# A change to a kernel

A Trainium2 kernel in raw Bass. Each change is traced through the code before it is run; then its result is given, and at the end why.

## The inputs

The reference program's inputs, by name, type and shape:

~~~text
L0_attn_x: float32 [1, 2048, 128]
L0_attn_Wq: float32 [128, 128]
L0_attn_bq: float32 [128]
L0_attn_Wk: float32 [128, 128]
L0_attn_bk: float32 [128]
L0_attn_Wv: float32 [128, 128]
L0_attn_bv: float32 [128]
L0_attn_Wo: float32 [128, 128]
L0_attn_bo: float32 [128]
L0_attn_U: float32 [8, 8]
L0_attn_V: float32 [8, 8]
L0_ffn_Wqkv: float32 [6, 128, 3072]
L0_ffn_q_scale: float32 [6, 64]
L0_ffn_k_scale: float32 [6, 64]
L0_ffn_Wo: float32 [6, 1024, 128]
L0_ffn_ln_g: float32 [6, 128]
L0_ffn_ln_b: float32 [6, 128]
L0_ffn_W1: float32 [6, 128, 682]
L0_ffn_b1: float32 [6, 682]
L0_ffn_W2: float32 [6, 341, 128]
L0_ffn_b2: float32 [6, 128]
~~~

## The kernel

This version passes the check below. Parts that the changes do not touch are left out, as marked.

~~~python
from contextlib import ExitStack
import numpy as np
import concourse.bass as bass
from concourse import mybir
F32 = mybir.dt.float32
BF16 = mybir.dt.bfloat16
F32R = mybir.dt.float32r
ALU = mybir.AluOpType
ACT = mybir.ActivationFunctionType
AX = mybir.AxisListType
P = 128
T = 2048
NT = T // P
CH = 512
NC = T // CH
# ... lines 16 to 19 left out
MAXROW = len(PAIRS) * HD
STACK = 64
VC = 32
DEPTH = 6
DH = 64
INNER = H * DH
WIN = 32
NP = H // 2
FF = int(P * 4 * 2 / 3)
FM = -(-FF // P)
FL = FF - (FM - 1) * P
NEG = -1.0e30
def tables():
# ... lines 33 to 36 left out
    base = (half.astype(np.float64) + 0.4 * DH) / (1.4 * DH)
    base = np.concatenate([base, base])
    local = (np.arange(T) % P - P // 2) / (WIN // 2)
    scale = base[None, :] ** local[:, None]
# ... lines 41 to 43 left out
    rot = np.stack([8.0 * lay(cos * scale), 8.0 * lay(sin * scale), lay(cos / scale), lay(sin / scale)], 1)
    carry = np.tile(base ** (P / (WIN // 2)), 2)[:, None]
# ... lines 46 to 49 left out
    ident = np.eye(P)
    f = lambda a: np.ascontiguousarray(a, dtype=np.float32)
    return {"rot": f(rot), "carry": f(carry), "mask": f(mask), "ident": f(ident)}
# ... lines 53 to 58 stand in the diff
EVERY = 5
CUTS = [(n, layer, slice(c, c + width)) for n, width, total in (("Wqkv", CH, 3 * INNER), ("W1", FF, 2 * FF))
        for layer in range(DEPTH) for c in range(0, total, width)]
V_BANKS = (5, 6, 7, 4)
SCALE = 1.0 / float(np.sqrt(np.float32(HD)))
SEMS = ("ld_id ld_tab ld_x0 ld_x1 ld_w ld_bd const zeroA idb lnA sqA rA_arg rA_ln rA_exp rA_fix fold_mm fold xT_mm xT skew z_mm z_hi z_rest z_mid z_sub z_low "
        "v_mm va ld_stack0 ld_stack1 ld_stack2 ld_stack3 sc_mm sc_max nm_max nm_T nm_part ld_max0 ld_max1 pr_mm E_out0 E_out1 E_out2 pv o_ev "
        "ld_o0 ld_o1 ld_cut cut st_cut "
        "ld_wqkv0 ld_wqkv1 ld_wqkv2 ld_wo ld_mask mask zeroB ld_gains0 ld_gains1 ld_w1 ld_w2 ld_cols0 ld_cols1 ld_rot0 ld_rot1 "
        "q_out k_out v_out qT_out0 qT_out1 kT_out0 kT_out1 oT_out y_out mean_out var_out up_out0 up_out1 up_out2 down_out att_out fin_out "
        "x_hi x_lo proj0 proj1 proj2 sq0 sq1 ss0 ss1 rB_arg rB_ln rB_exp rB_sq rB_t rB_f rB_r "
        "rt rotq_c rotq_s rotq q_scaled rotk_c rotk_s rotk k_scaled turn00 turn01 turn10 turn11 k_kept "
        "score_mm sm_max smexp sm_sum sm_rec pnorm pT shift0 shift1 moved0 moved1 pv_mm y_mm "
        "mean_mm lnsq var_mm rL_ln rL_exp rL_sq rL_fix rL_x ln_x xl_hi xl_gain xl_lo up_mm0 up_mm1 up_mm2 gelu0 gelu1 gelu2 down_mm "
        "ld_sums sums_rec st_sums ld_att att_norm att_mm ld_x_c fin_sum fin_T st_out").split()
class Waiter:
    def __init__(self, e):
        self.e, self.top = e, {}
    def wait_ge(self, sem, count):
        if count > self.top.get(sem.name, 0):
            self.e.wait_ge(sem, count)
# ... lines 80 to 94 stand in the diff
         "score": ((0, 1), (0, 1)), "mean": ((7,), (7,)), "var": ((4,), (4,)),
         "up0": ((4, 5), (4, 5)), "up1": ((2, 3), (2, 3)), "up2": ((6, 7), (6, 7)),
         "down": ((6,), (6,)), "att": ((7,), (5,)), "finish": ((7,), (7,))}
OUT = {"q": "q_out", "k": "k_out", "v": "v_out", "q_turn0": "qT_out0", "q_turn1": "qT_out1", "k_turn0": "kT_out0", "k_turn1": "kT_out1",
       "values": "oT_out", "output": "y_out", "score": "smexp",
       "mean": "mean_out", "var": "var_out", "up0": "up_out0", "up1": "up_out1", "up2": "up_out2", "down": "down_out", "att": "att_out",
       "finish": "fin_out"}
def bank_users():
    users, last = {}, {}
    def take(stage, unit):
        if unit is not None:
            of = BANKS[stage][unit % 2]
            users[stage, unit] = [last[b] for b in of if b in last]
            last.update({b: (stage, unit) for b in of})
    for u in range(FIRST, LAST):
        take("score", tile(u - 3))
        take("finish", late(u - 12))
        take("q", tile(u - 1))
        take("values", tile(u - 5))
        take("k", tile(u - 1))
        take("output", tile(u - 5))
# ... lines 116 to 130 stand in the diff
    for u in range(H * NT + AHEAD):
        for c in range(NC):
            if u >= AHEAD:
# ... lines 134 to 139 left out
def memory(nc, ctx, d):
# ... lines 141 to 144 left out
    m.x_rows = d["x"].rearrange("a (i p) d -> p (a i) d", p=P)
    def sb(c, n, shape, dt=F32):
        return c.enter_context(nc.sbuf_tensor(n, shape, dt))
    def ps(c, n, shape, dt=F32):
        return c.enter_context(nc.psum_tensor(n, shape, dt))
    m.stream = [sb(ctx, f"stream{i}", [P, T + 1]) for i in range(2)]
# ... lines 151 to 153 left out
    m.ones = sb(ctx, "ones", [P, P])
    m.carry = sb(ctx, "carry", [P, 1])
    m.mask_bf = sb(ctx, "mask_bf", [P, 2, NP, 2 * WIN], BF16)
    with ExitStack() as a:
# ... lines 158 to 180 left out
        m.E_ps = [ps(a, f"E_ps{i}", [P, CH]) for i in range(3)]
        m.O_ps = ps(a, "O_ps", [P, CH])
        m.banks = [m.S_ps[0][:, 0, :], m.S_ps[0][:, 1, :], m.S_ps[1][:, 0, :], m.S_ps[1][:, 1, :], m.E_ps[0][:, :],
                   m.E_ps[1][:, :], m.E_ps[2][:, :], m.O_ps[:, :]]
    with ExitStack() as b:
        m.w_1 = sb(b, "w_1", [P, 2, 2 * FF], F32R)
        m.rot = [sb(b, f"rot{i}", [P, 4, DH]) for i in range(2)]
        m.x_cut = [sb(b, f"x_cut{i}", [P, 2, P], F32R) for i in range(2)]
        m.w_2, m.b_1, m.cols = sb(b, "w_2", [P, FM, P]), [sb(b, f"b_1{i}", [P, 2, FM]) for i in range(2)], [
            sb(b, f"cols{i}", [P, 3]) for i in range(2)]
# ... lines 191 to 204 left out
        m.mxB = sb(b, "mxB", [P, 3, H])
        m.o_T = sb(b, "o_T", [P, NP, P])
        m.xl, m.xl_cut = sb(b, "xl", [P, CH]), sb(b, "xl_cut", [P, 2, CH], F32R)
        m.lnb, m.lnv, m.lnr = sb(b, "lnb", [P, CH]), sb(b, "lnv", [P, CH]), sb(b, "lnr", [P, CH])
        m.hid = sb(b, "hid", [P, FM, CH])
        m.gel = [sb(b, f"gel{i}", [P, CH]) for i in range(2)]
        m.x_c = sb(b, "x_c", [P, CH // P, P])
        m.sums, m.y_part, m.r_part = sb(b, "sums", [P, H * T // P]), sb(b, "y_part", [P, CH]), sb(b, "r_part", [P, CH])
        m.att = sb(b, "att", [P, T])
        m.ps = [ps(b, f"B_ps{i}", [P, 2, CH]) for i in range(4)]
    m.e_turn = exp_turns()
    m.users = bank_users()
    return m
def stack_rows(h, size):
    return slice(64 * (h % 2), 64 * (h % 2) + size)
def rows_of(h):
    return slice(h * HD, (h + 1) * HD)
def place(u):
    layer, i = divmod(u, NT)
    return layer, i, slice(i * P, (i + 1) * P)
def chunk_cols(g, skew=0):
    return slice(g * CH + skew, (g + 1) * CH + skew)
def mlp_width(k):
    return P if k < FM - 1 else FL
# ... lines 229 to 241 left out
class Banks:
    def __init__(self, m, s):
        self.m, self.s = m, s
    def one(self, stage, unit):
        b, = BANKS[stage][unit % 2]
        return self.m.ps[b // 2][:, b % 2, :]
    def two(self, stage, unit):
        return self.m.ps[BANKS[stage][unit % 2][0] // 2][:, :, :]
    def wait_free(self, w, stage, unit):
        for had, n in self.m.users[stage, unit]:
            w.wait_ge(self.s[OUT[had]], n + 1 - (CHUNKS - NC if had == "finish" else 0))
def wait_part_a(w, s):
    w.wait_ge(s["skew"], 2 * NC)
# ... lines 255 to 265 left out
def sync_a(e, w, m, s, d):
# ... lines 267 to 279 left out
    def stack(h):
        sl, base = h // 2 % 2, 64 * (h % 2)
        w.wait_ge(s["pr_mm"], 64 * (h - 3))
        w.wait_ge(s["zeroA"], 11)
        for part, done in enumerate(("z_hi", "z_mid", "z_low")):
# ... lines 285 to 290 left out
    def cut_weights(k):
        if 0 < k <= len(CUTS):
            n, layer, c = CUTS[k - 1]
# ... lines 294 to 296 left out
        if k < len(CUTS):
            n, layer, c = CUTS[k]
# ... lines 299 to 331 left out
def sync_b(e, w, m, s, d, out_rows):
# ... lines 333 to 345 left out
    def load_w1(n):
        for k in range(FM):
            w.wait_ge(s[f"up_mm{k}"], NC * n)
        for k in range(2):
            e.dma_start(m.w_1[:, k, :].bitcast(F32), m.cut_dram["W1"][k, n]).then_inc(s["ld_w1"], 16)
    def load_w2(n):
        w.wait_ge(s["down_mm"], NC * n)
        e.dma_start(m.w_2[:, 0:FM - 1, :], d["W2"][n][0:(FM - 1) * P, :].rearrange("(k p) n -> p k n", p=P)).then_inc(s["ld_w2"], 16)
        e.dma_start(m.w_2[0:FL, FM - 1, :], d["W2"][n][(FM - 1) * P:FF, :]).then_inc(s["ld_w2"], 16)
    def load_cols(n):
        b, cols, b_1, sem = d["b1"][n], m.cols[n % 2], m.b_1[n % 2], s[f"ld_cols{n % 2}"]
        w.wait_ge(s["down_out"], NC * (n - 1))
        for i in range(2):
            for k in range(FM):
                o, r = i * FF + k * P, mlp_width(k)
                e.dma_start(b_1[0:r, i, k:k + 1], b[o:o + r].rearrange("(p o) -> p o", o=1)).then_inc(sem, 16)
        for i, nme in enumerate(("ln_g", "ln_b", "b2")):
            e.dma_start(cols[:, i:i + 1], d[nme][n].rearrange("(p o) -> p o", o=1)).then_inc(sem, 16)
# ... lines 364 to 384 left out
    def load_sums():
        e.dma_start(m.sums[:, :], m.l_dram.rearrange("h (k c) -> (h k) c", k=P // H)).then_inc(s["ld_sums"], 16)
    def store_sums():
        w.wait_ge(s["sums_rec"], 1)
        e.dma_start(m.r_dram.rearrange("h (k c) -> (h k) c", k=P // H), m.sums[:, :]).then_inc(s["st_sums"], 16)
    def load_dense(g):
        w.wait_ge(s["st_sums"], 16)
        w.wait_ge(s["att_norm"], g)
        w.wait_ge(s["att_mm"], g)
        e.dma_start(m.y_part[:, :], m.y_dram[:, chunk_cols(g)]).then_inc(s["ld_att"], 16)
        for h in range(H):
            e.dma_start(m.r_part[rows_of(h), :], m.r_dram[h:h + 1, chunk_cols(g)].to_broadcast([HD, CH])).then_inc(s["ld_att"], 16)
    def load_x(g):
# ... lines 398 to 406 stand in the diff
    load_gains(0)
    load_sums()
    load_w1(0)
    load_w2(0)
    load_cols(0)
    for x in range(min(0, -1), END + 12):
        if 0 < x < END:
            load_rot(x)
        n, i = divmod(x - 0, NT)
        if 0 < n < DEPTH and i == 0:
            load_qkv(n, 0)
        if tile(x - 3) is not None:
            shift_v(x - 3)
        if x == 8:
            store_sums()
# ... lines 422 to 428 stand in the diff
            load_wo(n)
        n, i = divmod(x - 9, NT)
        if 0 < n < DEPTH and i == 0:
            load_w2(n)
        c = late(x - 11)
        if c is not None:
            store_out(c)
        n, i = divmod(x - 0, NT)
        if 0 < n < DEPTH and i == 0:
            load_qkv(n, 1)
        n, i = divmod(x - 7, NT)
        if 0 < n < DEPTH and i == 0:
            load_w1(n)
        n, i = divmod(x - 0, NT)
# ... lines 443 to 445 left out
            move_probs(x - 3)
        n, i = divmod(x, NT)
        if 0 <= n < DEPTH - 1 and i == NT // 2:
# ... lines 449 to 455 stand in the diff
        w.wait_ge(s["const"], 1 + i)
        e.memset(m.stream[i][64:P, 0:1], 0.0).then_inc(s["const"], 1)
    w.wait_ge(s["const"], 3)
    e.memset(m.bdV[:, :], 0.0).then_inc(s["zeroA"], 1)
    e.memset(m.bdU[:, :], 0.0).then_inc(s["zeroA"], 1)
    for h in range(4):
        rows = slice(64 * (h % 2) + 32, 64 * (h % 2) + STACK)
        w.wait_ge(s["zeroA"], 2 * h + 2)
        e.memset(m.QS[h // 2][rows, :], 0.0).then_inc(s["zeroA"], 1)
        w.wait_ge(s["zeroA"], 2 * h + 3)
        e.memset(m.KS[h // 2][rows, :], 1.0).then_inc(s["zeroA"], 1)
    w.wait_ge(s["zeroA"], 10)
    e.memset(m.va[:, :, :, :], 1.0).then_inc(s["zeroA"], 1)
    for g in range(NC):
        w.wait_ge(s["xT"], g + 1)
        w.wait_ge(s["zeroA"], 11)
        w.wait_ge(s["skew"], 2 * g)
        e.tensor_copy(m.stream[0][0:64, chunk_cols(g)], m.xn_T[0:64, chunk_cols(g)]).then_inc(s["skew"], 1)
        w.wait_ge(s["skew"], 2 * g + 1)
        e.tensor_copy(m.stream[0][64:P, chunk_cols(g, 1)], m.xn_T[64:P, chunk_cols(g)]).then_inc(s["skew"], 1)
    w.wait_ge(s["skew"], 2 * NC)
    for k, (n, layer, c) in enumerate(CUTS):
# ... lines 478 to 483 left out
        e.tensor_tensor(lo, raw, hi, ALU.subtract).then_inc(s["cut"], 1)
def gpsimd_b(e, w, m, s):
    view = lambda a: a.rearrange("p (h d) -> p h d", h=H)
    def low_x(u):
        if u is None:
            return
        layer, i, c = place(u)
        w.wait_ge(s["x_hi"], u + 1)
        e.tensor_tensor(m.x_cut[u % 2][:, 1, :], m.stream[0][:, c], m.x_cut[u % 2][:, 0, :], ALU.subtract).then_inc(s["x_lo"], 1)
    def scale_probs(u):
# ... lines 494 to 497 left out
        e.tensor_tensor(pb[:, :, :, :], pb[:, :, :, :],
                        m.mxB[:, 2, :].unsqueeze(1).unsqueeze(3).to_broadcast([P, 2, H, WIN]), ALU.mult).then_inc(s["pnorm"], 1)
    def rotary(u):
        if u is None:
            return
        layer, st = u // NT, u % 2
# ... lines 504 to 562 left out
def scalar_a(e, w, m, s, d):
# ... lines 564 to 579 left out
    def high_part(i, g):
        n = "qk"[i]
        w.wait_ge(s["z_mm"], NC * i + g + 1)
        e.activation(m.zp[n][:, 0, chunk_cols(g)], m.banks[(5 + NC * i + g) % 8], ACT.Identity,
                     bias=m.b_z["b" + n][:, 0:1]).then_inc(s["z_hi"], 1)
# ... lines 585 to 596 left out
        bank = m.banks[V_BANKS[g]]
# ... lines 598 to 620 left out
def scalar_b(e, w, m, s):
    banks = Banks(m, s)
# ... lines 623 to 641 left out
    def turned_q(u, hf):
        if u is None:
            return
        bank = banks.one(f"q_turn{hf}", u).rearrange("p (a b) -> p a b", b=P)
        w.wait_ge(s[f"turn0{hf}"], u + 1)
        w.wait_ge(s["score_mm"], u)
        e.activation(m.q_T[:, 4 * hf:4 * hf + 4, :], bank, ACT.Copy).then_inc(s[f"qT_out{hf}"], 1)
    def turned_k(u, hf):
        if u is None:
            return
        bank = banks.one(f"k_turn{hf}", u).rearrange("p (a b) -> p a b", b=P)
        w.wait_ge(s[f"turn1{hf}"], u + 1)
        w.wait_ge(s["score_mm"], u - 1)
        w.wait_ge(s["zeroB"], 2)
        e.activation(m.k_T[u % 2][:, 4 * hf:4 * hf + 4, WIN:WIN + P], bank, ACT.Copy).then_inc(s["k_kept"], 1)
        w.wait_ge(s["score_mm"], u)
        w.wait_ge(s["ld_tab"], 16)
        e.activation(m.k_T[(u + 1) % 2][:, 4 * hf:4 * hf + 4, 0:WIN], bank[:, :, P - WIN:P], ACT.Copy,
                     scale=m.carry[:, 0:1]).then_inc(s[f"kT_out{hf}"], 1)
    def values_out(u):
# ... lines 662 to 665 left out
        e.activation(m.o_T[:, :, :].rearrange("p (g j) i -> p g (j i)", g=2), banks.two("values", u), ACT.Copy).then_inc(s["oT_out"], 1)
    def exponentials(u):
        if u is None:
            return
        pb, sc = m.pr[u % 2], banks.two("score", u).rearrange("p a (h w c) -> p (a h) w c", w=2, c=WIN)
        w.wait_ge(s["sm_max"], u + 1)
        w.wait_ge(s["pT"], u - 1)
        for h in range(H):
            a = e.activation(pb[:, :, h, :], sc[:, h, :, :], ACT.Exp, bias=m.mxB[:, 0, h:h + 1], scale=1.0)
        a.then_inc(s["smexp"], 1)
    def keep_v(u):
# ... lines 677 to 682 left out
        e.activation(m.v[u % NV][:, :].rearrange("p (a b) -> p a b", a=2), banks.two("v", u), ACT.Copy).then_inc(s["v_out"], 1)
    def high_x(u):
        if u is None:
            return
        layer, i, c = place(u)
        if layer:
            w.wait_ge(s["down_out"], (layer - 1) * NC + i // NC + 1)
        for j in range(3):
            w.wait_ge(s[f"proj{j}"], u - 1)
        e.activation(m.x_cut[u % 2][:, 0, :], m.stream[0][:, c], ACT.Copy).then_inc(s["x_hi"], 1)
# ... lines 693 to 736 stand in the diff
            w.wait_ge(s["up_out2"], c)
        if k == 1:
# ... lines 739 to 746 stand in the diff
        w.wait_ge(s["att_mm"], g + 1)
        e.activation(m.att[:, chunk_cols(g)], banks.one("att", g), ACT.Identity, bias=m.bo[:, 0:1]).then_inc(s["att_out"], 1)
    e.preload_act_table_set("natural_log_exp_and_others")
    wait_part_a(w, s)
    for u in range(FIRST, LAST):
        exponentials(tile(u - 4))
        squares(tile(u - 2), 1)
        turned_q(tile(u - 3), 0)
        turned_q(tile(u - 3), 1)
# ... lines 756 to 772 stand in the diff
def vector_a(e, w, m, s):
    mean, var = m.stat[:, 0, :], m.stat[:, 1, :]
    c, t, r = m.stat[:, 2, :], m.stat[:, 3, :], m.stat[:, 4, :]
    halves = [slice(i * NT // 2, (i + 1) * NT // 2) for i in range(2)]
    wide = lambda a: a.unsqueeze(2).to_broadcast([P, NT // 2, P])
    for i, hf in enumerate(halves):
        x = m.x_tok[:, hf, :]
        w.wait_ge(s[f"ld_x{i}"], 16)
        e.tensor_reduce(mean[:, hf], x, AX.X, ALU.add).then_inc(s["lnA"], 1)
        w.wait_ge(s["lnA"], 3 * i + 1)
        e.tensor_scalar(mean[:, hf], mean[:, hf], 1.0 / P, None, ALU.mult).then_inc(s["lnA"], 1)
        w.wait_ge(s["lnA"], 3 * i + 2)
        e.tensor_tensor(x, x, wide(mean[:, hf]), ALU.subtract).then_inc(s["lnA"], 1)
    for i, hf in enumerate(halves):
        w.wait_ge(s["sqA"], i + 1)
        e.tensor_reduce(var[:, hf], m.sq[:, hf, :], AX.X, ALU.add).then_inc(s["lnA"], 1)
    w.wait_ge(s["lnA"], 8)
    e.tensor_scalar(c, var, 1.0 / P, 1e-5, ALU.mult, ALU.add).then_inc(s["rA_arg"], 1)
    w.wait_ge(s["rA_exp"], 1)
    e.tensor_tensor(t, r, r, ALU.mult).then_inc(s["rA_fix"], 1)
    w.wait_ge(s["rA_fix"], 1)
    e.scalar_tensor_tensor(out=t, in0=t, scalar=-0.5, in1=c, op0=ALU.mult, op1=ALU.mult).then_inc(s["rA_fix"], 1)
    w.wait_ge(s["rA_fix"], 2)
    e.scalar_tensor_tensor(out=r, in0=t, scalar=1.5, in1=r, op0=ALU.add, op1=ALU.mult).then_inc(s["rA_fix"], 1)
    w.wait_ge(s["rA_fix"], 3)
    for i, hf in enumerate(halves):
        e.tensor_tensor(m.sq[:, hf, :], m.x_tok[:, hf, :], wide(r[:, hf]), ALU.mult).then_inc(s["lnA"], 1)
    for i, n in enumerate(("Wq", "Wk", "Wv")):
        w.wait_ge(s["fold_mm"], i + 1)
        e.tensor_scalar(m.w_z[n][:, :], m.banks[i + 1][:, 0:P], SCALE if i == 0 else 1.0, None, ALU.mult).then_inc(s["fold"], 1)
    for i, n in enumerate(("bq", "bk")):
        w.wait_ge(s["fold_mm"], i + 4)
        e.tensor_scalar(m.b_z[n][:, :], m.banks[i + 4][:, 0:1], SCALE if i == 0 else 1.0, None, ALU.mult).then_inc(s["fold"], 1)
# ... lines 806 to 812 left out
    e.tensor_tensor(m.bo[:, :], m.bo[:, :], m.banks[0][:, 0:1], ALU.add).then_inc(s["fold"], 1)
    def high_rest(i, g):
        n, c = "qk"[i], chunk_cols(g)
        w.wait_ge(s["z_hi"], NC * i + g + 1)
        e.scalar_tensor_tensor(out=m.z[n][:, c], in0=m.banks[(5 + NC * i + g) % 8], scalar=m.b_z["b" + n][:, 0:1],
                               in1=m.zp[n][:, 0, c], op0=ALU.add, op1=ALU.subtract).then_inc(s["z_rest"], 1)
# ... lines 819 to 853 left out
def vector_b(e, w, m, s):
    banks = Banks(m, s)
# ... lines 856 to 879 left out
    def rotate_sin(u, i):
# ... lines 881 to 888 left out
        e.tensor_tensor(ts[:, :, 0:half], raw[:, :, half:DH], wide(sn[:, 0:half], half), ALU.mult).then_inc(s[f"rot{n}_s"], 1)
        e.tensor_tensor(ts[:, :, half:DH], raw[:, :, 0:half], wide(sn[:, half:DH], half), ALU.mult).then_inc(s[f"{n}_out"], 1)
    def wait_x(layer, g):
        if layer:
            w.wait_ge(s["down_out"], (layer - 1) * NC + g + 1)
# ... lines 894 to 900 left out
    def maxima(u):
# ... lines 902 to 905 left out
        e.tensor_reduce(m.mxB[:, 0, :], banks.two("score", u).rearrange("p a (b c) -> p (a b) c", c=2 * WIN), AX.X, ALU.max,
                        negate=True).then_inc(s["sm_max"], 1)
    def prob_sums(u):
# ... lines 909 to 911 left out
        e.tensor_reduce(m.mxB[:, 1, :], m.pr[u % 2][:, :, :, :].rearrange("p w h c -> p h w c"), AX.XY, ALU.add).then_inc(s["sm_sum"], 1)
# ... lines 913 to 918 left out
    def residual_1(u):
        if u is None:
            return
        layer, i, c = place(u)
        o, bank = slice(c.start + 1, c.stop + 1), banks.one("output", u)
        w.wait_ge(s["y_mm"], u + 1)
        wait_x(layer, i // NC)
        wait_x(layer, min(i // NC + 1, NC - 1))
        e.tensor_tensor(m.stream[1][0:64, c], bank[0:64, 0:P], m.stream[0][0:64, c], ALU.add)
        e.tensor_tensor(m.stream[1][64:P, o], bank[64:P, 0:P], m.stream[0][64:P, o], ALU.add).then_inc(s["y_out"], 1)
# ... lines 929 to 1008 stand in the diff
    def dense_norm(g):
        if g is None:
            return
        w.wait_ge(s["ld_att"], 16 * (H + 1) * (g + 1))
        e.tensor_tensor(m.y_part[:, :], m.y_part[:, :], m.r_part[:, :], ALU.mult).then_inc(s["att_norm"], 1)
    wait_part_a(w, s)
    w.wait_ge(s["ld_mask"], 16)
# ... lines 1016 to 1032 stand in the diff
        if u == 6:
            sums_reciprocal()
        dense_norm(dense_turn(u))
# ... lines 1036 to 1048 stand in the diff
    for i, n in enumerate(("Wq", "Wk", "Wv")):
        e.matmul(m.banks[1 + i][:, 0:P], m.w_raw[n][:, :], m.bdV[:, :], start=True, stop=True).then_inc(s["fold_mm"], 1)
    for i, n in enumerate(("bq", "bk", "bv")):
# ... lines 1052 to 1063 left out
    for i, n in enumerate(("Wq", "Wk")):
        for g in range(NC):
# ... lines 1066 to 1068 left out
            e.matmul(m.banks[(5 + NC * i + g) % 8], m.w_z[n][:, :], m.xn_T[:, chunk_cols(g)], start=True, stop=True).then_inc(s["z_mm"], 1)
    for g in range(NC):
        bank = m.banks[V_BANKS[g]]
        w.wait_ge(s["z_rest"], 2 * NC if g == NC - 1 else g + 1)
        for j in range(4):
            i, c = 4 * g + j, slice(j * P, (j + 1) * P)
            mm = e.matmul(bank[:, c], m.xn_T[:, i * P:(i + 1) * P], m.w_z["Wv"][:, :], start=(j == 0), stop=True, skip_group_check=True)
        mm.then_inc(s["v_mm"], 1)
    w.wait_ge(s["z_rest"], NC)
    turns = ExpTurns(m, s)
    def scores(h, i, hf):
        n, sl, rows = (h * NT + i) * 2 + hf, h // 2 % 2, stack_rows(h, MAXROW)
        w.wait_ge(s[f"ld_stack{h % 4}"], 32 * len(PAIRS) * (h // 4 + 1))
        w.wait_ge(s["sc_max"], n - 1)
        for c in range(2):
            k = (2 * hf + c) * CH
            mm = e.matmul(m.S_ps[n % 2][:, c, :], m.QS[sl][rows, i * P:(i + 1) * P], m.KS[sl][rows, k:k + CH],
                          start=True, stop=True)
        mm.then_inc(s["sc_mm"], 1)
    def probs(h, j, c):
        n, sl, rows = (h * NT + j) * NC + c, h // 2 % 2, stack_rows(h, STACK)
# ... lines 1090 to 1121 left out
def tensor_b(e, w, m, s):
    banks = Banks(m, s)
    def cut_product(bank, left, right):
        e.matmul(bank, left[0], right[0], start=True, stop=False)
        e.matmul(bank, left[0], right[1], start=False, stop=False)
        return e.matmul(bank, left[1], right[0], start=False, stop=True)
    def project(u, which):
        if u is None:
            return
        bank, xc = banks.two("qkv"[which], u), m.x_cut[u % 2]
# ... lines 1132 to 1135 left out
        for hf in range(2):
            o = which * INNER + hf * CH
            mm = cut_product(bank[:, hf, :], [xc[:, k, :] for k in range(2)], [m.w_qkv[:, k, o:o + CH] for k in range(2)])
# ... lines 1139 to 1143 left out
        bank = banks.one(name, u).rearrange("p (a b) -> p a b", b=P)
# ... lines 1145 to 1150 left out
    def score(u):
        if u is None:
            return
        bank, kt = banks.two("score", u).rearrange("p a (b c) -> p a b c", c=2 * WIN), m.k_T[u % 2]
# ... lines 1155 to 1163 left out
        for p in range(NP):
            for par in range(2):
                r = slice(DH * par, DH * (par + 1))
                for q in range(P // WIN):
                    mm = e.matmul(bank[WIN * q:WIN * (q + 1), par, p, :], m.q_T[r, p, WIN * q:WIN * (q + 1)],
                                  kt[r, p, WIN * q:WIN * q + 2 * WIN], start=False, stop=True, skip_group_check=True)
        mm.then_inc(s["score_mm"], 1)
    def values(u):
        if u is None:
            return
        bank = banks.two("values", u).rearrange("p g (j a b i) -> p (g j) a b i", a=2, b=2, i=WIN)
# ... lines 1175 to 1178 left out
        for j in range(NP):
            for b, v in enumerate((m.vs[u % 2], m.v[u % NV])):
                for par in range(2):
                    at, d = slice(DH * par, DH * (par + 1)), (2 * j + par) * DH
                    mm = e.matmul(bank[at, j, :, b, :], v[:, d:d + DH], m.xy[u % 2][:, b, :, par * NP + j, :],
                                  start=(b == 0 and j % (NP // 2) == 0), stop=True, skip_group_check=True)
        mm.then_inc(s["pv_mm"], 1)
    def output(u):
        if u is None:
            return
        bank = banks.one("output", u)
# ... lines 1190 to 1192 left out
        for p in range(NP):
            mm = e.matmul(bank[:, 0:P], m.w_o[:, p, :], m.o_T[:, p, :], start=(p == 0), stop=(p == NP - 1))
        mm.then_inc(s["y_mm"], 1)
# ... lines 1196 to 1232 stand in the diff
            return
        w.wait_ge(s["att_norm"], g + 1)
        banks.wait_free(w, "att", g)
        e.matmul(banks.one("att", g), m.w_out[:, :], m.y_part[:, :], start=True, stop=True).then_inc(s["att_mm"], 1)
    def finish(c):
# ... lines 1238 to 1247 stand in the diff
        score(tile(u - 3))
        finish(late(u - 12))
        project(tile(u - 1), 0)
        values(tile(u - 5))
        project(tile(u - 1), 1)
        output(tile(u - 5))
# ... lines 1254 to 1268 stand in the diff
        s = {n: ctx.enter_context(nc.semaphore(n)) for n in SEMS}
        block = ctx.enter_context(nc.Block())
        @block.sync
# ... lines 1272 to 1314 left out
~~~

## The check

Each version is built for the chip and then run in the instruction-level simulator with its race detector on. The run must end, and the outputs must be finite and agree with the reference within bounds. A version can fail by a data race, a semaphore race, a deadlock, NaN or inf, wrong values, a read of memory that it has not written, or a refusal by the build. The simulator fills memory that was never written with NaN and refuses most reads of bytes that still belong to an earlier tile.

## Change 1, to the kernel above

~~~diff
--- before.py
+++ after.py
@@ -53,6 +53,7 @@
 END = DEPTH * NT
 CHUNKS = DEPTH * NC
 FIRST, LAST = 0, END + 17
+CLOSE = END + 3
 AHEAD = NT + 3
 NPT = 8
 NV = 4
@@ -80,15 +81,32 @@
             self.top[sem.name] = count
 def tile(x):
     return x if 0 <= x < END else None
-def chunk(x):
+def piece(x):
+    if x == END - 3:
+        return CHUNKS - 1
+    if x == END - 1:
+        return CHUNKS
     c, r = divmod(x - 3, 4)
-    return c if r == 0 and 0 <= c < CHUNKS else None
+    return c if r == 0 and 0 <= c < CHUNKS - 1 else None
+def up_piece(x):
+    if piece(x) == CHUNKS - 2:
+        return None
+    return CHUNKS - 2 if piece(x - 1) == CHUNKS - 2 else piece(x)
+def chunk_of(p):
+    return min(p, CHUNKS - 1)
+def part_of(p):
+    return slice(0, CH) if p < CHUNKS - 1 else slice(0, CH // 2) if p == CHUNKS - 1 else slice(CH // 2, CH)
+def piece_cols(p, skew=0):
+    part, base = part_of(p), chunk_of(p) % NC * CH + skew
+    return slice(base + part.start, base + part.stop)
+def tiles_done(p):
+    return 4 * chunk_of(p) + part_of(p).stop // P
 def dense_turn(x):
     g, r = divmod(x - 22, 8)
     return g if r == 0 and 0 <= g < NC else None
 def late(x):
-    c = chunk(x)
-    return c if c is not None and c >= CHUNKS - NC else None
+    p = piece(x)
+    return p if p is not None and p >= CHUNKS - NC else None
 BANKS = {"q": ((4, 5), (4, 5)), "k": ((2, 3), (2, 3)), "v": ((0, 1), (4, 5)),
          "q_turn0": ((4,), (4,)), "q_turn1": ((1,), (5,)), "k_turn0": ((6,), (6,)),
          "k_turn1": ((0,), (7,)), "values": ((6, 7), (6, 7)), "output": ((7,), (7,)),
@@ -116,15 +134,15 @@
         take("k_turn0", tile(u - 2))
         take("q_turn0", tile(u - 2))
         take("q_turn1", tile(u - 2))
-        take("mean", chunk(u - 5))
+        take("mean", piece(u - 5))
         take("k_turn1", tile(u - 2))
         take("v", tile(u - 1))
-        take("up0", chunk(u - 8))
-        take("up2", chunk(u - 8))
-        take("var", chunk(u - 6))
-        take("down", chunk(u - 10))
+        take("var", piece(u - 6))
+        take("up0", up_piece(u - 8))
+        take("up2", up_piece(u - 8))
+        take("down", piece(u - 10))
         take("att", dense_turn(u))
-        take("up1", chunk(u - 8))
+        take("up1", up_piece(u - 8))
     return users
 def exp_turns():
     e = {}
@@ -398,9 +416,11 @@
         w.wait_ge(s["st_out"], 16 * g)
         e.dma_start(m.x_c[:, :, :], m.x_rows[:, 4 * g:4 * g + 4, :]).then_inc(s["ld_x_c"], 16)
     def store_out(c):
-        g = c % NC
+        g, pt = c - (CHUNKS - NC), part_of(c)
+        k = pt.start // P, pt.stop // P
+        rows = 4 * min(g, NC - 1)
         w.wait_ge(s["fin_out"], g + 1)
-        e.dma_start(out_rows[:, 4 * g:4 * g + 4, :], m.x_c[:, :, :]).then_inc(s["st_out"], 16)
+        e.dma_start(out_rows[:, rows + k[0]:rows + k[1], :], m.x_c[:, k[0]:k[1], :]).then_inc(s["st_out"], 16)
     wait_part_a(w, s)
     e.dma_start(m.lnb[:, 0:4 * WIN], d["mask"].rearrange("p a b -> p (a b)")).then_inc(s["ld_mask"], 16)
     load_rot(0)
@@ -422,7 +442,7 @@
         if dense_turn(x + 4) is not None:
             load_dense(dense_turn(x + 4))
         c = late(x - 8)
-        if c is not None:
+        if c is not None and c < CHUNKS:
             load_x(c % NC)
         n, i = divmod(x - 4, NT)
         if 0 < n < DEPTH and i == 0:
@@ -449,7 +469,7 @@
             load_gains(n + 1)
         if 0 < n < DEPTH and i == 0:
             load_cols(n)
-    w.wait_ge(s["st_out"], 16 * NC)
+    w.wait_ge(s["st_out"], 16 * (NC + 1))
 def gpsimd_a(e, w, m, s):
     e.memset(m.ones[:, :], 1.0 / P).then_inc(s["const"], 1)
     for i in range(2):
@@ -693,44 +713,49 @@
     def deviation_squares(c):
         if c is None:
             return
+        pt = part_of(c)
         w.wait_ge(s["mean_out"], c + 1)
-        w.wait_ge(s["rL_fix"], c)
-        e.activation(m.lnb[:, :], m.xl[:, :], ACT.Square).then_inc(s["lnsq"], 1)
+        w.wait_ge(s["rL_fix"], chunk_of(c))
+        e.activation(m.lnb[:, pt], m.xl[:, pt], ACT.Square).then_inc(s["lnsq"], 1)
     def ln_root_estimate(c):
         if c is None:
             return
+        pt = part_of(c)
         w.wait_ge(s["var_out"], c + 1)
-        e.activation(m.lnb[:, :], m.lnv[:, :], ACT.Ln).then_inc(s["rL_ln"], 1)
+        e.activation(m.lnb[:, pt], m.lnv[:, pt], ACT.Ln).then_inc(s["rL_ln"], 1)
         w.wait_ge(s["rL_ln"], c + 1)
-        w.wait_ge(s["ln_x"], c)
-        e.activation(m.lnr[:, :], m.lnb[:, :], ACT.Exp, scale=-0.5).then_inc(s["rL_exp"], 1)
+        w.wait_ge(s["ln_x"], chunk_of(c))
+        e.activation(m.lnr[:, pt], m.lnb[:, pt], ACT.Exp, scale=-0.5).then_inc(s["rL_exp"], 1)
         w.wait_ge(s["rL_exp"], c + 1)
-        e.activation(m.lnb[:, :], m.lnr[:, :], ACT.Square).then_inc(s["rL_sq"], 1)
+        e.activation(m.lnb[:, pt], m.lnr[:, pt], ACT.Square).then_inc(s["rL_sq"], 1)
     def high_ln(c):
         if c is None:
             return
+        pt = part_of(c)
         w.wait_ge(s["ln_x"], c + 1)
-        n = c // NC
+        n = chunk_of(c) // NC
         cols = m.cols[n % 2]
         w.wait_ge(s[f"ld_cols{n % 2}"], 144 * (n // 2 + 1))
         for k in range(FM):
-            w.wait_ge(s[f"up_mm{k}"], c)
-        e.activation(m.xl_cut[:, 0, :], m.xl[:, :], ACT.Identity, bias=cols[:, 1:2], scale=cols[:, 0:1]).then_inc(s["xl_hi"], 1)
+            w.wait_ge(s[f"up_mm{k}"], chunk_of(c))
+        e.activation(m.xl_cut[:, 0, pt], m.xl[:, pt], ACT.Identity, bias=cols[:, 1:2], scale=cols[:, 0:1]).then_inc(s["xl_hi"], 1)
     def scale_shift(c):
         if c is None:
             return
-        cols = m.cols[c // NC % 2]
+        pt = part_of(c)
+        cols = m.cols[chunk_of(c) // NC % 2]
         w.wait_ge(s["xl_hi"], c + 1)
-        e.activation(m.xl[:, :], m.xl[:, :], ACT.Identity, bias=cols[:, 1:2], scale=cols[:, 0:1]).then_inc(s["xl_gain"], 1)
+        e.activation(m.xl[:, pt], m.xl[:, pt], ACT.Identity, bias=cols[:, 1:2], scale=cols[:, 0:1]).then_inc(s["xl_gain"], 1)
     def gelu_table(c):
-        if c is not None:
+        if c is not None and c < CHUNKS:
             e.preload_act_table_set("gelu_and_others")
     def root_table(c):
-        if c is not None:
+        if c is not None and c < CHUNKS - 1:
             e.preload_act_table_set("natural_log_exp_and_others")
     def gelu(c, k):
         if c is None:
             return
+        pt = part_of(c)
         r = mlp_width(k)
         w.wait_ge(s[f"up_mm{k}"], c + 1)
         if k == 0:
@@ -739,8 +764,8 @@
             w.wait_ge(s["up_out1"], c)
         if k == 2:
             w.wait_ge(s["up_out0"], c + 1)
-        e.activation(m.gel[k % 2][0:r, :], banks.two(f"up{k}", c)[0:r, 0, :], ACT.Gelu,
-                     bias=m.b_1[c // NC % 2][0:r, 1, k:k + 1]).then_inc(s[f"gelu{k}"], 1)
+        e.activation(m.gel[k % 2][0:r, pt], banks.two(f"up{k}", c)[0:r, 0, pt], ACT.Gelu,
+                     bias=m.b_1[chunk_of(c) // NC % 2][0:r, 1, k:k + 1]).then_inc(s[f"gelu{k}"], 1)
     def dense_output(g):
         if g is None:
             return
@@ -756,17 +781,17 @@
         turned_k(tile(u - 3), 0)
         turned_k(tile(u - 3), 1)
         keep_v(tile(u - 2))
-        deviation_squares(chunk(u - 6))
-        high_ln(chunk(u - 8))
-        ln_root_estimate(chunk(u - 7))
+        deviation_squares(piece(u - 6))
+        high_ln(piece(u - 8))
+        ln_root_estimate(piece(u - 7))
         dense_output(dense_turn(u - 1))
-        gelu_table(chunk(u - 9))
-        gelu(chunk(u - 9), 0)
+        gelu_table(up_piece(u - 9))
+        gelu(up_piece(u - 9), 0)
         high_x(tile(u))
-        gelu(chunk(u - 9), 1)
-        gelu(chunk(u - 9), 2)
-        root_table(chunk(u - 9))
-        scale_shift(chunk(u - 8))
+        gelu(up_piece(u - 9), 1)
+        gelu(up_piece(u - 9), 2)
+        root_table(up_piece(u - 9))
+        scale_shift(piece(u - 8))
         root_estimate(tile(u - 2))
         squares(tile(u - 1), 0)
         values_out(tile(u - 5))
@@ -929,80 +954,87 @@
     def deviation(c):
         if c is None:
             return
+        pt = part_of(c)
         w.wait_ge(s["mean_mm"], c + 1)
-        w.wait_ge(s["xl_lo"], c)
-        e.tensor_tensor(m.xl[:, :], m.stream[1][:, chunk_cols(c % NC)], banks.one("mean", c),
+        w.wait_ge(s["xl_lo"], chunk_of(c))
+        e.tensor_tensor(m.xl[:, pt], m.stream[1][:, piece_cols(c)], banks.one("mean", c)[:, pt],
                         ALU.subtract).then_inc(s["mean_out"], 1)
     def add_epsilon(c):
         if c is None:
             return
+        pt = part_of(c)
         w.wait_ge(s["var_mm"], c + 1)
-        w.wait_ge(s["ln_x"], c)
-        e.tensor_scalar(m.lnv[:, :], banks.one("var", c), 1e-5, None, ALU.add).then_inc(s["var_out"], 1)
+        w.wait_ge(s["ln_x"], chunk_of(c))
+        e.tensor_scalar(m.lnv[:, pt], banks.one("var", c)[:, pt], 1e-5, None, ALU.add).then_inc(s["var_out"], 1)
     def first_scale(c):
         if c is None:
             return
+        pt = part_of(c)
         w.wait_ge(s["rL_exp"], c + 1)
         w.wait_ge(s["lnsq"], c + 1)
-        e.tensor_tensor(m.xl[:, :], m.xl[:, :], m.lnr[:, :], ALU.mult).then_inc(s["rL_x"], 1)
+        e.tensor_tensor(m.xl[:, pt], m.xl[:, pt], m.lnr[:, pt], ALU.mult).then_inc(s["rL_x"], 1)
     def ln_root_slope(c):
         if c is None:
             return
+        pt = part_of(c)
         w.wait_ge(s["rL_sq"], c + 1)
-        e.scalar_tensor_tensor(out=m.lnv[:, :], in0=m.lnb[:, :], scalar=-0.5, in1=m.lnv[:, :], op0=ALU.mult,
+        e.scalar_tensor_tensor(out=m.lnv[:, pt], in0=m.lnb[:, pt], scalar=-0.5, in1=m.lnv[:, pt], op0=ALU.mult,
                                op1=ALU.mult).then_inc(s["rL_fix"], 1)
     def ln_root_fix(c):
         if c is None:
             return
+        pt = part_of(c)
         w.wait_ge(s["rL_x"], c + 1)
         w.wait_ge(s["rL_fix"], c + 1)
-        e.scalar_tensor_tensor(out=m.xl[:, :], in0=m.lnv[:, :], scalar=1.5, in1=m.xl[:, :], op0=ALU.add,
+        e.scalar_tensor_tensor(out=m.xl[:, pt], in0=m.lnv[:, pt], scalar=1.5, in1=m.xl[:, pt], op0=ALU.add,
                                op1=ALU.mult).then_inc(s["ln_x"], 1)
     def low_ln(c):
         if c is None:
             return
+        pt = part_of(c)
         w.wait_ge(s["xl_gain"], c + 1)
         for k in range(FM):
-            w.wait_ge(s[f"up_mm{k}"], c)
-        e.tensor_tensor(m.xl_cut[:, 1, :], m.xl[:, :], m.xl_cut[:, 0, :], ALU.subtract).then_inc(s["xl_lo"], 1)
+            w.wait_ge(s[f"up_mm{k}"], chunk_of(c))
+        e.tensor_tensor(m.xl_cut[:, 1, pt], m.xl[:, pt], m.xl_cut[:, 0, pt], ALU.subtract).then_inc(s["xl_lo"], 1)
     def gated(c, k):
         if c is None:
             return
-        r, bank = mlp_width(k), banks.two(f"up{k}", c)
+        r, bank, pt = mlp_width(k), banks.two(f"up{k}", c), part_of(c)
         w.wait_ge(s[f"gelu{k}"], c + 1)
-        w.wait_ge(s["down_mm"], c)
-        e.scalar_tensor_tensor(out=m.hid[0:r, k, :], in0=bank[0:r, 1, :], scalar=m.b_1[c // NC % 2][0:r, 0, k:k + 1],
-                               in1=m.gel[k % 2][0:r, :], op0=ALU.add, op1=ALU.mult).then_inc(s[f"up_out{k}"], 1)
+        w.wait_ge(s["down_mm"], chunk_of(c))
+        e.scalar_tensor_tensor(out=m.hid[0:r, k, pt], in0=bank[0:r, 1, pt], scalar=m.b_1[chunk_of(c) // NC % 2][0:r, 0, k:k + 1],
+                               in1=m.gel[k % 2][0:r, pt], op0=ALU.add, op1=ALU.mult).then_inc(s[f"up_out{k}"], 1)
     def residual_2(c):
         if c is None:
             return
-        layer, g = divmod(c, NC)
-        bank, cols = banks.one("down", c), m.cols[layer % 2]
+        layer, g = divmod(chunk_of(c), NC)
+        bank, cols = banks.one("down", c)[:, part_of(c)], m.cols[layer % 2]
         w.wait_ge(s["down_mm"], c + 1)
         w.wait_ge(s["x_hi"], layer * NT + min(4 * g + 4, NT - 1) + 1)
         w.wait_ge(s["x_lo"], layer * NT + min(4 * g + 4, NT - 1) + 1)
-        w.wait_ge(s["y_out"], 4 * c + 4)
-        e.scalar_tensor_tensor(out=m.stream[0][0:64, chunk_cols(g)], in0=bank[0:64, :], scalar=cols[0:64, 2:3],
-                               in1=m.stream[1][0:64, chunk_cols(g)], op0=ALU.add, op1=ALU.add)
-        e.scalar_tensor_tensor(out=m.stream[0][64:P, chunk_cols(g, 1)], in0=bank[64:P, :], scalar=cols[64:P, 2:3],
-                               in1=m.stream[1][64:P, chunk_cols(g, 1)], op0=ALU.add,
+        w.wait_ge(s["y_out"], tiles_done(c))
+        e.scalar_tensor_tensor(out=m.stream[0][0:64, piece_cols(c)], in0=bank[0:64, :], scalar=cols[0:64, 2:3],
+                               in1=m.stream[1][0:64, piece_cols(c)], op0=ALU.add, op1=ALU.add)
+        e.scalar_tensor_tensor(out=m.stream[0][64:P, piece_cols(c, 1)], in0=bank[64:P, :], scalar=cols[64:P, 2:3],
+                               in1=m.stream[1][64:P, piece_cols(c, 1)], op0=ALU.add,
                                op1=ALU.add).then_inc(s["down_out"], 1)
     def final_sum(c):
         if c is None:
             return
-        g = c % NC
-        ac = m.att[:, chunk_cols(g)]
+        g = c - (CHUNKS - NC)
+        ac = m.att[:, piece_cols(c)]
         w.wait_ge(s["down_out"], c + 1)
-        w.wait_ge(s["att_out"], g + 1)
-        e.tensor_tensor(ac[0:64, :], ac[0:64, :], m.stream[0][0:64, chunk_cols(g)], ALU.add)
-        e.tensor_tensor(ac[64:P, :], ac[64:P, :], m.stream[0][64:P, chunk_cols(g, 1)], ALU.add).then_inc(s["fin_sum"], 1)
+        w.wait_ge(s["att_out"], min(g, NC - 1) + 1)
+        e.tensor_tensor(ac[0:64, :], ac[0:64, :], m.stream[0][0:64, piece_cols(c)], ALU.add)
+        e.tensor_tensor(ac[64:P, :], ac[64:P, :], m.stream[0][64:P, piece_cols(c, 1)], ALU.add).then_inc(s["fin_sum"], 1)
     def final_add(c):
         if c is None:
             return
-        xc = m.x_c[:, :, :]
-        w.wait_ge(s["fin_T"], c % NC + 1)
-        w.wait_ge(s["ld_x_c"], 16 * (c % NC + 1))
-        e.tensor_tensor(xc, banks.one("finish", c).rearrange("p (j f) -> p j f", f=P), xc, ALU.add).then_inc(s["fin_out"], 1)
+        g, pt = c - (CHUNKS - NC), part_of(c)
+        xc = m.x_c[:, pt.start // P:pt.stop // P, :]
+        w.wait_ge(s["fin_T"], g + 1)
+        w.wait_ge(s["ld_x_c"], 16 * (min(g, NC - 1) + 1))
+        e.tensor_tensor(xc, banks.one("finish", c)[:, pt].rearrange("p (j f) -> p j f", f=P), xc, ALU.add).then_inc(s["fin_out"], 1)
     def sums_reciprocal():
         w.wait_ge(s["ld_sums"], 16)
         e.reciprocal(m.sums[:, :], m.sums[:, :]).then_inc(s["sums_rec"], 1)
@@ -1016,17 +1048,19 @@
     e.tensor_copy(m.mask_bf[:, :, :, :], m.lnb[:, 0:4 * WIN].rearrange("p (a b) -> p a b", a=2).unsqueeze(2).to_broadcast(
         [P, 2, NP, 2 * WIN])).then_inc(s["mask"], 1)
     for u in range(FIRST, LAST):
-        gated(chunk(u - 9), 2)
-        final_sum(late(u - 11))
-        ln_root_slope(chunk(u - 7))
+        gated(up_piece(u - 9), 2)
+        if u <= CLOSE:
+            ln_root_slope(piece(u - 7))
         maxima(tile(u - 3))
         rotate_cos(tile(u - 1), 0)
         square_sums(tile(u - 1), 0)
         rotate_sin(tile(u - 1), 0)
-        ln_root_fix(chunk(u - 7))
+        if u <= CLOSE:
+            ln_root_fix(piece(u - 7))
         residual_1(tile(u - 5))
         prob_sums(tile(u - 3))
-        low_ln(chunk(u - 8))
+        final_sum(late(u - 11))
+        low_ln(piece(u - 8))
         rotate_cos(tile(u - 1), 1)
         prob_reciprocals(tile(u - 3))
         rotate_sin(tile(u - 1), 1)
@@ -1036,13 +1070,18 @@
         final_add(late(u - 11))
         square_sums(tile(u - 1), 1)
         root_argument(tile(u - 1))
-        gated(chunk(u - 8), 0)
-        gated(chunk(u - 8), 1)
-        deviation(chunk(u - 5))
-        add_epsilon(chunk(u - 6))
+        deviation(piece(u - 5))
+        add_epsilon(piece(u - 6))
+        gated(up_piece(u - 8), 0)
+        gated(up_piece(u - 8), 1)
         blocks(tile(u - 3))
-        residual_2(chunk(u - 10))
-        first_scale(chunk(u - 6))
+        if u >= CLOSE:
+            first_scale(piece(u - 6))
+            ln_root_slope(piece(u - 6))
+            ln_root_fix(piece(u - 6))
+        residual_2(piece(u - 10))
+        if u < CLOSE:
+            first_scale(piece(u - 6))
 def tensor_a(e, w, m, s):
     w.wait_ge(s["ld_w"], 128)
     w.wait_ge(s["ld_bd"], 512)
@@ -1196,37 +1235,37 @@
     def mean(c):
         if c is None:
             return
-        layer, g = divmod(c, NC)
-        w.wait_ge(s["y_out"], 4 * c + 4)
+        w.wait_ge(s["y_out"], tiles_done(c))
         banks.wait_free(w, "mean", c)
-        e.matmul(banks.one("mean", c), m.ones[:, :], m.stream[1][:, chunk_cols(g)], start=True,
+        e.matmul(banks.one("mean", c)[:, part_of(c)], m.ones[:, :], m.stream[1][:, piece_cols(c)], start=True,
                  stop=True).then_inc(s["mean_mm"], 1)
     def variance(c):
         if c is None:
             return
+        pt = part_of(c)
         w.wait_ge(s["lnsq"], c + 1)
         banks.wait_free(w, "var", c)
-        e.matmul(banks.one("var", c), m.ones[:, :], m.lnb[:, :], start=True, stop=True).then_inc(s["var_mm"], 1)
+        e.matmul(banks.one("var", c)[:, pt], m.ones[:, :], m.lnb[:, pt], start=True, stop=True).then_inc(s["var_mm"], 1)
     def up_product(c, k):
         if c is None:
             return
-        bank, r = banks.two(f"up{k}", c), mlp_width(k)
+        bank, r, pt = banks.two(f"up{k}", c), mlp_width(k), part_of(c)
         w.wait_ge(s["xl_lo"], c + 1)
-        w.wait_ge(s["ld_w1"], 32 * (c // NC + 1))
+        w.wait_ge(s["ld_w1"], 32 * (chunk_of(c) // NC + 1))
         banks.wait_free(w, f"up{k}", c)
         for hf, o in ((0, FF + k * P), (1, k * P)):
-            mm = cut_product(bank[0:r, hf, :], [m.w_1[:, i, o:o + r] for i in range(2)], [m.xl_cut[:, i, :] for i in range(2)])
+            mm = cut_product(bank[0:r, hf, pt], [m.w_1[:, i, o:o + r] for i in range(2)], [m.xl_cut[:, i, pt] for i in range(2)])
         mm.then_inc(s[f"up_mm{k}"], 1)
     def down_product(c):
         if c is None:
             return
         for k in range(FM):
             w.wait_ge(s[f"up_out{k}"], c + 1)
-        w.wait_ge(s["ld_w2"], 32 * (c // NC + 1))
+        w.wait_ge(s["ld_w2"], 32 * (chunk_of(c) // NC + 1))
         banks.wait_free(w, "down", c)
         for k in range(FM):
             r = mlp_width(k)
-            mm = e.matmul(banks.one("down", c), m.w_2[0:r, k, :], m.hid[0:r, k, :], start=(k == 0), stop=(k == FM - 1))
+            mm = e.matmul(banks.one("down", c)[:, part_of(c)], m.w_2[0:r, k, :], m.hid[0:r, k, part_of(c)], start=(k == 0), stop=(k == FM - 1))
         mm.then_inc(s["down_mm"], 1)
     def dense_output(g):
         if g is None:
@@ -1238,10 +1277,10 @@
         if c is None:
             return
         bank = banks.one("finish", c).rearrange("p (j f) -> p j f", f=P)
-        w.wait_ge(s["fin_sum"], c % NC + 1)
+        w.wait_ge(s["fin_sum"], c - (CHUNKS - NC) + 1)
         banks.wait_free(w, "finish", c)
-        for j in range(CH // P):
-            o = c % NC * CH + j * P
+        for j in range(part_of(c).start // P, part_of(c).stop // P):
+            o = chunk_of(c) % NC * CH + j * P
             t = e.transpose(bank[:, j, :], m.att[:, o:o + P], m.ident[:, :])
         t.then_inc(s["fin_T"], 1)
     for u in range(FIRST, LAST):
@@ -1254,15 +1293,15 @@
         turn(tile(u - 2), 1, 0)
         turn(tile(u - 2), 0, 0)
         turn(tile(u - 2), 0, 1)
-        mean(chunk(u - 5))
+        mean(piece(u - 5))
         turn(tile(u - 2), 1, 1)
         project(tile(u - 1), 2)
-        up_product(chunk(u - 8), 0)
-        up_product(chunk(u - 8), 2)
-        variance(chunk(u - 6))
-        down_product(chunk(u - 10))
+        variance(piece(u - 6))
+        up_product(up_piece(u - 8), 0)
+        up_product(up_piece(u - 8), 2)
+        down_product(piece(u - 10))
         dense_output(dense_turn(u))
-        up_product(chunk(u - 8), 1)
+        up_product(up_piece(u - 8), 1)
 def build(nc, d, out):
     with ExitStack() as ctx:
         m = memory(nc, ctx, d)
~~~

### Trace

1. The diff in order.
- `CLOSE = END + 3`. `chunk` becomes `piece`, with `up_piece`, `chunk_of`, `part_of`, `piece_cols` and `tiles_done`. Chunk 23 is split into pieces 23 and 24.
- `bank_users`: `var` (bank 4) moves before `up0` (4, 5) and `up2` (6, 7). The `up*` stages use `up_piece`.
- `store_out`, `load_x` and the final `st_out` wait: half-chunk stores from `x_c`, with the count now 16 * 5.
- Scalar: `deviation_squares`, `ln_root_estimate`, `high_ln`, `scale_shift` and `gelu` work on column parts of `lnb`, `lnr`, `xl`, `xl_cut` and `gel`.
- Vector functions: `deviation`, `add_epsilon`, `first_scale`, the root fixes, `low_ln`, `gated`, `residual_2`, `final_sum` and `final_add` take parts. Several waits change from `c` to `chunk_of(c)`.
- Vector loop: `final_sum` moves later, `deviation` and `add_epsilon` move before `gated` 0 and 1, and the root chain is regrouped from `CLOSE`.
- Tensor: `mean`, `variance`, `up_product`, `down_product` and `finish` take parts, and `variance` is issued earlier.

2. Constants. `DEPTH` = 6 and NT = 2048/128 = 16, so END = 96. NC = 4, CHUNKS = 24, LAST = 113 and CLOSE = 99. `piece(3)` = 0, `piece(7)` = 1 and `piece(47)` = 11. At the end, `piece(87)` = 21, `piece(91)` = 22 (88/4, below 23), `piece(93)` = 23, `piece(95)` = 24 and `piece(99)` = None, since 24 is not below 23. `up_piece(91)` = None, `up_piece(92)` = 22, `up_piece(93)` = 23 and `up_piece(95)` = 24. Each piece appears once and in order.

3. Parts. `part_of(22)` = 0:512, `part_of(23)` = 0:256 and `part_of(24)` = 256:512. `tiles_done(22)` = 88 + 4 = 92, `tiles_done(23)` = 92 + 2 = 94 and `tiles_done(24)` = 96. `piece_cols(23)` = 1536:1792 and `piece_cols(24)` = 1792:2048, and the skewed form ends at 2049, the width of `stream`. No access is out of bounds.

4. Is the bank bookkeeping in the same order as the tensor queue? `bank_users` takes mean, k_turn1, v, var, up0, up2, down, att, up1. The loop issues `mean`, `turn(.., 1, 1)`, `project(.., 2)`, `variance`, `up_product` 0 and 2, `down_product`, `dense_output`, `up_product` 1. The two orders match.

5. Do the reorderings matter in a middle trip? Chunk c has `deviation` at u = 4c + 8, `add_epsilon` at 4c + 9, and `gated` 0 and 1 at 4c + 11. These residues mod 4 are 0, 1 and 3, so the moved calls are never both active in one trip before the tail. `variance(c + 1)` and `down_product(c)` meet at u = 4c + 13, var first in both lists.

6. Can the later `final_sum` block the vector engine? Piece 20 gives `late(83)`, so `final_sum` is at u = 94, still before `final_add(late(u - 11))` in that trip. `finish(late(u - 12))` is in tensor trip 95, after `score(92)`. The calls `final_sum` now follows (`maxima(91)`, `residual_1(89)` and `prob_sums(91)` among them) already preceded `final_add`. No new work therefore stands before the first blocking use of `fin_T`.

7. Middle trips of the `xl` protocol. `deviation(c)` executes `w.wait_ge(s["xl_lo"], chunk_of(c))`, and the printed producer is `low_ln`, with `.then_inc(s["xl_lo"], 1)`. For c = 10, `deviation` is at u = 48 and needs 10. `low_ln(piece(u - 8))` for piece 9 (x = 39) is at u = 47, and 10 increments come from pieces 0..9. The wait is met one trip earlier on the same vector queue. For c = 22, `deviation` is at u = 96 and needs 22, and `low_ln(21)` (x = 87) is at u = 95. It is met.

8. The same protocol at piece 23. `piece(u - 5)` = 23 needs u = 98. `chunk_of(23)` = 23, so `deviation(23)` waits for `xl_lo` >= 23. That value needs `low_ln` for pieces 0..22. `low_ln(piece(u - 8))` gives piece 22 when u - 8 = 91, so at u = 99. `low_ln` was not moved with `CLOSE`. Thus vector trip 98 waits on an increment that vector trip 99 issues.

9. Could something skip the wait or supply the count? `Waiter.wait_ge` skips only when the count is not above `self.top`. The largest earlier `xl_lo` count on this queue is 22, from `deviation(22)`, and 23 is above it. At u = 98 the issued `low_ln` calls end with piece 21, so `xl_lo` is 22. No other printed line increments `xl_lo`, and `up_product` only waits on it. The left-out lines in `vector_b` cover other functions, and the loop calls for `low_ln` and `deviation` are both in the diff. The Trainium skill says the vector queue is strict FIFO, so trip 99 cannot pass the blocked wait.

10. Does the vector queue reach that point? `mean(piece(u - 5))` for 23 is at tensor trip 98 and needs `y_out` >= 94. `residual_1(tile(93))` is in vector trip 98 before `deviation`, and `output(tile(93))` is in tensor trip 98 before `mean`. So `mean_mm` can reach 24. If an earlier wait in the tail stuck instead, that would be a hang too.

11. Would the order be sound without that wait? `ln_root_fix(22)` runs at u = 98 (u - 7 = 91, and 98 <= CLOSE). `scale_shift(22)` is at scalar trip 99 and still rewrites all of `xl`. So `deviation(23)` at 98 truly conflicts with live data, and the wait guards a real dependency. It is not a miscount.

12. Remaining places. For 23, `first_scale`, `ln_root_slope` and `ln_root_fix` run at u = 99, and `ln_root_slope` and `ln_root_fix` are excluded at u = 100 by `u <= CLOSE`. For 24 they run at 101. `ln_root_slope(22)` runs at 98 only. Each runs once. `deviation(24)` at u = 100 also waits for 23, which `low_ln(22)` at 99 would meet. Stores total 5, matching `16 * (NC + 1)`. `load_x` skips piece 24, and `final_add` uses `min(g, NC - 1) + 1`, so the loads agree.

13. Weighing. The bank order, parts and store counts close. The certain fault, on every schedule, is at vector trip 98: `deviation(23)` requires `xl_lo` = 23 while its 23rd increment stands behind it on the same in-order queue, in trip 99. Nothing before that trip shows a race or a bad operand in the printed lines. The forecast is a deadlock.

Verdict before the run: it deadlocks (chance of passing: 3 in 100).

### Result

The version deadlocked.

~~~text
DeadlockException: Deadlock detected!
simulate(): machine quiescent with 13 timeline(s) still parked — deadlock:
  Core 0: DVE waits for PE, PE waits for DVE.
  Core 0: DVE is stuck at I-19181 (EventSemaphore, just before kernel.py:1037): fin_T (Sem252) is 1 and must be >= 2. PE I-39687 (Matmult, kernel.py:1284) would add 1, but comes 3 instructions after I-39684, where PE is stuck; 3 more instructions would add to it.
  Core 0: PE is stuck at I-39684 (Matmult, kernel.py:1284): mean_out (Sem174) is 23 and must be >= 24. DVE I-19185 (TensorTensor, kernel.py:960) would add 1, but comes 3 instructions after I-19181, where DVE is stuck; 1 more instruction would add to it.
  Core 0: PL is stuck at I-39891 (EventSemaphore, just after kernel.py:518): barrier_Pool_Activation_PE_DVE_SP_gather (Sem96) is 0 and must be >= 4. ACT I-39882 (Drain, just after kernel.py:767) would add 1, but comes 40 instructions after I-13691, where ACT is stuck; 3 more instructions would add to it.
  Core 0: SP is stuck at I-2415 (DMACopy, kernel.py:423): fin_out (Sem181) is 1 and must be >= 2. DVE I-19182 (TensorTensor, kernel.py:1037) would add 1, but comes 1 instruction after I-19181, wher
~~~

## Trying a fix

DVE, in trip 98, waits in `final_add(21)` for `fin_T` 2. PE's `finish(21)`, trip 99, waits for bank 7: `mean_out` 24, from `deviation(23)`, behind DVE's blocked call. The line `if x == END - 3:` put `mean(23)` in trip 98. The message is cut at SP. Behind it stand step 8's `xl_lo` wait and a third: `load_x(3)`, x = 101, wants `st_out` 48, but `store_out(22)` is at x = 102. END - 2 puts `deviation(23)` behind `low_ln(22)`; since `up2` of piece 23 then holds bank 7 from trip 102 until `gated` in 103, `final_add` must follow that `gated`, yet precede `residual_1`, whose `values` need `fin_out`. `load_x` at x - 9 reaches 103, after the store.

~~~diff
--- before.py
+++ after.py
@@ -83,5 +83,5 @@
     return x if 0 <= x < END else None
 def piece(x):
-    if x == END - 3:
+    if x == END - 2:
         return CHUNKS - 1
     if x == END - 1:
@@ -442,5 +442,5 @@
         if dense_turn(x + 4) is not None:
             load_dense(dense_turn(x + 4))
-        c = late(x - 8)
+        c = late(x - 9)
         if c is not None and c < CHUNKS:
             load_x(c % NC)
@@ -1050,4 +1050,5 @@
     for u in range(FIRST, LAST):
         gated(up_piece(u - 9), 2)
+        final_add(late(u - 12))
         if u <= CLOSE:
             ln_root_slope(piece(u - 7))
@@ -1068,5 +1069,4 @@
             sums_reciprocal()
         dense_norm(dense_turn(u))
-        final_add(late(u - 11))
         square_sums(tile(u - 1), 1)
         root_argument(tile(u - 1))
~~~

`finish` and `final_add` now meet in trips 99, 103, 106 and 107, each after its bank's earlier readers. Pieces 23 and 24 run one trip apart on disjoint columns, and the root chain still takes each once, at 100 and 101. The last store is at x = 106, inside the loop. The risk is SP: `store_out` now holds `move_probs` until the next vector trip, and left-out waits in `blocks` are likely, not certainly, met by earlier moves. Chance of passing: 80 in 100.

The patched version passed the check.

The run confirms that the four edits together pass; no edit was tested alone, and the patched version was not run on a chip. They cure the cycle. Given up are one of piece 23's two trips of head start, the earlier `final_add` and the earlier `load_x`. "`final_add` must follow that `gated`, yet precede `residual_1`" holds only while `finish` keeps bank 7 and its place before `values`. The forecast's SP risk rested on left-out waits. Its list of trips in which `finish` and `final_add` meet leaves out 95, for piece 20.

## Why change 1 failed

The rule, from the code and the message: an in-order queue must not wait on a value that depends on its own later instruction. `final_add(late(u - 11))` waits for a `finish` one PE trip later, so everything that `finish` needs from DVE has to stand before that call. Before the change it did: chunk 23 had x = 95, so its mean came in trip 100, after the `finish` of piece 21. The Trainium skill's page on TensorE gives VectorE as strict FIFO and matmuls in program order, so a chip would hang too.

The trace in hindsight. The forecast of a deadlock was right, but the message reports another cycle. The recount of steps 7 to 9 holds, yet `final_add(21)` blocks first, so no run reached that wait. The patched version lacks it: `low_ln(22)` and `deviation(23)` both fall in trip 99, `low_ln` first.

Step 13's "The bank order, parts and store counts close" holds for the order of the lists, but not for the releases: at `finish(21)`, bank 7's last user is mean 23, whose release stands behind `final_add(21)`. Step 10 asks "Does the vector queue reach that point?" but checks only `residual_1`, `output` and `mean`; DVE stops earlier in trip 98. Step 6 examined piece 20 alone, and step 4 compared list order without the waits.

Step 12 is false in "so the loads agree": it matched the counts of `load_x` but not its place on the SP queue, where the load of piece 23 waits for a store issued a trip later.

To carry over. When a tail piece is moved to an earlier trip, recompute for each later user of its PSUM bank which release it now waits on, and check that the releasing instruction does not stand behind a wait for that same user. Do the same for each wait on an earlier piece's use of a shared buffer, such as `xl_lo`, and for each load that waits on a store of its own queue.
